# RNN then LSTM with residual adds, pipelined over four-step groups

A Trainium2 kernel in raw Bass, and a series of changes to it. Each change is traced through the code, then its result is given.

The kernel runs 128 time steps as 32 groups of four, in five overlapping stages: transpose `x`, form the RNN input product, run the RNN steps, form the LSTM input product, run the LSTM steps. Each engine walks the same `schedule`, with five unrolled iterations, a loop of two groups per trip and an unrolled tail; `at` carries the stage tests and the buffer parity. Input products split each operand into a high and a low F32R part and accumulate three products per `k` in one PSUM bank. The tensor engine does products and transposes, the vector engine adds and evacuations, the scalar engine activations and copies, gpsimd the residual adds, and the sync queue all DMAs. Hand-overs between engines are ordered by counting semaphores; inside the steps most awaited values are computed from `n`, `t` or both.

## The reference

~~~python
import numpy as np
import jax
import jax.numpy as jnp
def _softmax(x, axis=-1):
    return jax.nn.softmax(x, axis=axis)
def _gelu(x):
    return jax.nn.gelu(x, approximate=True)
def _silu(x):
    return jax.nn.silu(x)
def _sigmoid(x):
    return jax.nn.sigmoid(x)
def _layernorm(x, axis=-1, eps=1e-05):
    m = jnp.mean(x, axis=axis, keepdims=True)
    v = jnp.var(x, axis=axis, keepdims=True)
    return (x - m) / jnp.sqrt(v + eps)
def _scatter_add(tgt, idx, src, axis=0):
    return tgt.at[idx].add(src)
def _segment_sum(src, seg, n):
    return jax.ops.segment_sum(src, seg, n)
kernel_name = 'mk_cond_resid_d2_seqx_r2_a05498'
def setup_inputs(seed: int=0):
    np.random.seed(seed)
    _w = jnp.asarray
    def _rec_inputs():
        import jax
        import jax.numpy as jnp
        _rk = jax.random.key(seed)
        x = -0.000125 + 0.9999 * jax.random.normal(jax.random.fold_in(_rk, 1), (32, 128, 512), jnp.float32)
        _lenS = 128 - jax.random.randint(jax.random.fold_in(_rk, 7), (32,), 0, max(1, 128 // 4) + 1, jnp.int32)
        _lenS2 = 128 - jax.random.randint(jax.random.fold_in(_rk, 8), (32,), 0, max(1, 128 // 4) + 1, jnp.int32)
        cond_1024 = -0.00493535 + 1.00056 * jax.random.normal(jax.random.fold_in(_rk, 11), (32, 512), jnp.float32)
        return (x, cond_1024)
    x, cond_1024 = _rec_inputs()
    def _L0_cond_setup():
        import jax, jax.numpy as jnp
        import numpy as np
        N, T, D, H = (64, 256, 512, 512)
        key = jax.random.key(seed)
        k1, k2, k3, k4 = jax.random.split(key, 4)
        x = jax.random.normal(k1, (N, T, D), dtype=jnp.float32)
        h0 = jax.random.normal(k2, (N, H), dtype=jnp.float32)
        Wx = jax.random.normal(k3, (D, H), dtype=jnp.float32) / np.sqrt(D)
        Wh = jax.random.normal(k4, (H, H), dtype=jnp.float32) / np.sqrt(H)
        b = jnp.zeros((H,), dtype=jnp.float32)
        return {'x': x, 'h0': h0, 'Wx': Wx, 'Wh': Wh, 'b': b}
    _L0_cond_all = _L0_cond_setup()
    _L0_cond_in = {k: v for k, v in _L0_cond_all.items() if k in ('Wx', 'Wh', 'b')}
    del _L0_cond_all
    def _L1_cond_setup():
        import jax, jax.numpy as jnp
        import numpy as np
        import math
        N, T, D, H = (64, 256, 512, 512)
        key = jax.random.key(seed)
        k1, k2, k3, k4 = jax.random.split(key, 4)
        x = jax.random.normal(k1, (N, T, D), dtype=jnp.float32)
        h0 = jax.random.normal(k2, (N, H), dtype=jnp.float32)
        Wx = jax.random.normal(k3, (D, 4 * H), dtype=jnp.float32) / math.sqrt(D)
        Wh = jax.random.normal(k4, (H, 4 * H), dtype=jnp.float32) / math.sqrt(H)
        b = jnp.zeros((4 * H,), dtype=jnp.float32)
        return {'x': x, 'h0': h0, 'Wx': Wx, 'Wh': Wh, 'b': b}
    _L1_cond_all = _L1_cond_setup()
    _L1_cond_in = {k: v for k, v in _L1_cond_all.items() if k in ('Wx', 'Wh', 'b')}
    del _L1_cond_all
    return {'x': x, 'cond_1024': cond_1024, 'L0_cond_Wx': _L0_cond_in['Wx'], 'L0_cond_Wh': _L0_cond_in['Wh'], 'L0_cond_b': _L0_cond_in['b'], 'L1_cond_Wx': _L1_cond_in['Wx'], 'L1_cond_Wh': _L1_cond_in['Wh'], 'L1_cond_b': _L1_cond_in['b']}
def reference(x, cond_1024, L0_cond_Wx, L0_cond_Wh, L0_cond_b, L1_cond_Wx, L1_cond_Wh, L1_cond_b):
    import jax
    import jax.numpy as jnp
    def _L0_cond_ref(x, h0, Wx, Wh, b):
        import jax, jax.numpy as jnp
        import numpy as np
        N, T, D, H = (64, 256, 512, 512)
        xW = jnp.einsum('ntd,dh->nth', x, Wx) + b
        xW_t = jnp.swapaxes(xW, 0, 1)
        def step(prev_h, xw):
            next_h = jnp.tanh(prev_h @ Wh + xw)
            return (next_h, next_h)
        _, h_t = jax.lax.scan(step, h0, xW_t)
        return jnp.swapaxes(h_t, 0, 1)
    def _L1_cond_ref(x, h0, Wx, Wh, b):
        import jax, jax.numpy as jnp
        import numpy as np
        import math
        N, T, D, H = (64, 256, 512, 512)
        Hdim = h0.shape[1]
        xW = jnp.einsum('ntd,dg->ntg', x, Wx) + b
        def step(carry, xw_t):
            prev_h, prev_c = carry
            a = xw_t + prev_h @ Wh
            i = jax.nn.sigmoid(a[:, :Hdim])
            f = jax.nn.sigmoid(a[:, Hdim:2 * Hdim])
            o = jax.nn.sigmoid(a[:, 2 * Hdim:3 * Hdim])
            g = jnp.tanh(a[:, 3 * Hdim:])
            next_c = f * prev_c + i * g
            next_h = o * jnp.tanh(next_c)
            return ((next_h, next_c), next_h)
        c0 = jnp.zeros_like(h0)
        _, hs = jax.lax.scan(step, (h0, c0), jnp.swapaxes(xW, 0, 1))
        return jnp.swapaxes(hs, 0, 1)
    x = x + _L0_cond_ref(x, cond_1024, L0_cond_Wx, L0_cond_Wh, L0_cond_b)
    x = x + _L1_cond_ref(x, cond_1024, L1_cond_Wx, L1_cond_Wh, L1_cond_b)
    return x
_drawn_inputs = setup_inputs
def setup_inputs(seed=0):
    import zlib
    import numpy as np
    out = dict(_drawn_inputs(seed))
    spreads = {'L0_cond_b': (0.0, 0.1), 'L1_cond_b': (0.0, 0.295)}
    factors = {}
    for name, (base, spread) in spreads.items():
        noise = np.random.default_rng([zlib.crc32(name.encode()), seed]).standard_normal(out[name].shape)
        drawn = base * np.exp(spread * noise) if base else spread * noise
        out[name] = jnp.asarray(drawn.astype(out[name].dtype))
    for name, factor in factors.items():
        out[name] = (out[name] * factor).astype(out[name].dtype)
    return out
~~~

## The kernel

This version passes the check below.

~~~python
from contextlib import ExitStack
import concourse.bass as bass
from concourse import mybir
ALU = mybir.AluOpType
ACT = mybir.ActivationFunctionType
F32 = mybir.dt.float32
F32R = mybir.dt.float32r
P = 128
TG = 4
STAGES = 5
DMA = 16
def rnn_lstm_kernel(nc, x, h0, WxR, WhR, bR, WxL, WhL, bL, out):
    B, T, D = x.shape
    H = WhR.shape[0]
    J = H // P
    G = WhL.shape[1] // H
    GU = G * P
    NG = T // TG
    assert D == H and B * J == P and TG * B == P and J == TG and GU == 512
    ctx = ExitStack()
    with ctx:
        def sb(name, shape, dt=F32):
            return ctx.enter_context(nc.sbuf_tensor(name, shape, dt))
        def bank(name):
            return ctx.enter_context(nc.psum_tensor(name, [P, 512], F32))
        def sem(name):
            return ctx.enter_context(nc.semaphore(name))
        wxl_hi = sb("wxl_hi", [P, J, G * H], F32R)
        wxl_lo = sb("wxl_lo", [P, J, G * H], F32R)
        whl = sb("whl", [P, J, G * H])
        wxr_hi = sb("wxr_hi", [P, J, H], F32R)
        wxr_lo = sb("wxr_lo", [P, J, H], F32R)
        whr = sb("whr", [P, J, H])
        bias_l = sb("bias_l", [P, J, G, P])
        bias_r = sb("bias_r", [P, H])
        ident = sb("ident", [P, P])
        x_rows = sb("x_rows", [P, D])
        xT_hi = sb("xT_hi", [P, J, P], F32R)
        xT_lo = sb("xT_lo", [P, J, P], F32R)
        xT = sb("xT", [P, J, TG, B])
        yT = sb("yT", [P, J, TG, B])
        yT_hi = sb("yT_hi", [P, J, P], F32R)
        yT_lo = sb("yT_lo", [P, J, P], F32R)
        xr_sliced = sb("xr_sliced", [P, TG, P])
        xl_sliced = [sb("xl_sliced0", [P, TG, GU]), sb("xl_sliced1", [P, TG, GU])]
        x_sliced = sb("x_sliced", [P, TG, P])
        y_sliced = [sb("y_sliced0", [P, TG, P]), sb("y_sliced1", [P, TG, P])]
        result = sb("result", [P, TG, P])
        h0_sliced = sb("h0_sliced", [P, P])
        pre_r = sb("pre_r", [P, P])
        h_r = sb("h_r", [P, P])
        hT_r = sb("hT_r", [P, J, B])
        pre_l = sb("pre_l", [P, GU])
        gates = sb("gates", [P, GU])
        fc = sb("fc", [P, P])
        ig = sb("ig", [P, P])
        c = sb("c", [P, P])
        tanh_c = sb("tanh_c", [P, P])
        h_l = sb("h_l", [P, P])
        hT_l = sb("hT_l", [P, J, B])
        stage = xl_sliced
        ps_l = bank("ps_l")
        ps_r = bank("ps_r")
        ps_tr = bank("ps_tr")
        ps_tl = bank("ps_tl")
        ps_xt = bank("ps_xt")
        ps_xr = bank("ps_xr")
        ps_xl = [bank("ps_xl0"), bank("ps_xl1")]
        s_h0 = sem("h0_loaded")
        s_wxr = sem("wxr_loaded")
        s_whr = sem("whr_loaded")
        s_wxl = [sem("wxl_loaded0"), sem("wxl_loaded1")]
        s_whl = sem("whl_loaded")
        s_bias_r = sem("bias_r_loaded")
        s_bias_l = sem("bias_l_loaded")
        s_ident0 = sem("ident_zeroed")
        s_ident = sem("ident_ready")
        s_c0 = sem("c_zeroed")
        w_hi = sem("weights_high")
        w_split = sem("weights_split")
        x_rows_in = sem("x_rows_in")
        x_sliced_in = sem("x_sliced_in")
        x_T = sem("x_transposed")
        xT_high = sem("xT_high")
        xT_split = sem("xT_split")
        xT_whole = sem("xT_whole")
        xr_mm = sem("xr_product")
        xr_out = sem("xr_evacuated")
        rnn_mm = sem("rnn_product")
        rnn_pre = sem("rnn_preactivation")
        rnn_h = sem("rnn_h")
        rnn_T = sem("rnn_h_transposed")
        rnn_hT = sem("rnn_hT")
        y_done = sem("y_step")
        yT_done = sem("yT_step")
        yT_high = sem("yT_high")
        yT_split = sem("yT_split")
        xl_mm = sem("xl_product")
        xl_out = sem("xl_evacuated")
        lstm_mm = sem("lstm_product")
        lstm_pre = sem("lstm_preactivation")
        lstm_act = sem("lstm_activation")
        lstm_fc = sem("lstm_products_of_c")
        lstm_c = sem("lstm_c")
        lstm_h = sem("lstm_h")
        lstm_T = sem("lstm_h_transposed")
        lstm_hT = sem("lstm_hT")
        out_done = sem("out_step")
        stored = sem("out_stored")
        FIRST_FULL, LAST_FULL = STAGES, NG - 2
        def schedule(eng, step):
            for n in range(FIRST_FULL):
                step(n, n)
            assert (LAST_FULL + 1 - FIRST_FULL) % 2 == 0
            with eng.Fori(FIRST_FULL, LAST_FULL, 2) as n:
                step(n, FIRST_FULL)
                step(n + 1, FIRST_FULL + 1)
            for n in range(LAST_FULL + 1, NG + STAGES - 1):
                step(n, n)
        def works(at, stage_of):
            return 0 <= at - stage_of < NG
        def wait(eng, s, value):
            if not (isinstance(value, int) and value <= 0):
                eng.wait_ge(s, value)
        def sliced_dram(t, first):
            v = t.rearrange("b t (j u) -> j b t u", j=J)
            return [v[j, :, bass.ds(first, TG), :] for j in range(J)]
        block = ctx.enter_context(nc.Block())
        @block.sync
        def _(sp):
            def load_x_rows(group):
                src = x[:, bass.ds(group * TG, TG), :].rearrange("b t d -> t b d")
                sp.dma_start(x_rows[:, :], src).then_inc(x_rows_in, DMA)
            def load_x_sliced(group):
                for j, src in enumerate(sliced_dram(x, group * TG)):
                    sp.dma_start(x_sliced[j * B:(j + 1) * B, :, :], src).then_inc(x_sliced_in, DMA)
            def load_wxl(k):
                sp.dma_start(stage[(k + 1) % 2][:, :, :].rearrange("p a n -> p (a n)"),
                             WxL[k * P:(k + 1) * P, :]).then_inc(s_wxl[k % 2], DMA)
            def store(group):
                sp.wait_ge(out_done, TG * (group + 1))
                for j, dst in enumerate(sliced_dram(out, group * TG)):
                    sp.dma_start(dst, result[j * B:(j + 1) * B, :, :]).then_inc(stored, DMA)
            load_x_rows(0)
            for j in range(J):
                sp.dma_start(h0_sliced[j * B:(j + 1) * B, :], h0[:, j * P:(j + 1) * P]).then_inc(s_h0, DMA)
            sp.dma_start(stage[0][:, :, :], WxR.rearrange("(k p) n -> p k n", p=P)).then_inc(s_wxr, DMA)
            sp.dma_start(whr[:, :, :], WhR.rearrange("(k p) n -> p k n", p=P)).then_inc(s_whr, DMA)
            sp.dma_start(bias_r[:, :], bass.AP(tensor=bR.tensor, offset=0, ap=[[0, P], [1, H]])).then_inc(s_bias_r, DMA)
            for j in range(J):
                sp.dma_start(bias_l[:, j, :, :], bass.AP(tensor=bL.tensor, offset=j * P, ap=[[0, P], [H, G], [1, P]])
                             ).then_inc(s_bias_l, DMA)
            load_wxl(0)
            sp.wait_ge(w_split, 1)
            load_wxl(1)
            sp.dma_start(whl[:, :, :], WhL.rearrange("(k p) n -> p k n", p=P)).then_inc(s_whl, DMA)
            def body(n, at):
                if at == 2:
                    for k in (2, 3):
                        sp.wait_ge(w_split, k)
                        load_wxl(k)
                if works(at, 1):
                    wait(sp, y_done, (n - 1) * TG)
                    load_x_sliced(n - 1)
                if works(at, 4):
                    store(n - 4)
                if works(at + 1, 0):
                    sp.wait_ge(x_T, J * (n + 1))
                    load_x_rows(n + 1)
            schedule(sp, body)
            sp.wait_ge(stored, DMA * J * NG)
        def per_step(step):
            def body(n, at):
                for t in range(TG):
                    step(n, at, t)
            return body
        @block.gpsimd
        def _(pool):
            nc.gpsimd.memset(ident[:, :], 0.0).then_inc(s_ident0, 1)
            pool.wait_ge(s_ident0, 1)
            nc.gpsimd.affine_select(out=ident[:, :], in_=ident[:, :], compare_op=ALU.not_equal, fill=1.0, base=0,
                                    pattern=[[-1, P]], channel_multiplier=1).then_inc(s_ident, 1)
            def step(n, at, t):
                if works(at, 4):
                    s = (n - 4) * TG + t
                    if t == 0:
                        wait(pool, stored, DMA * J * (n - 4))
                    pool.wait_ge(lstm_h, s + 1)
                    nc.gpsimd.tensor_tensor(result[:, t, :], y_sliced[at % 2][:, t, :], h_l[:, :], ALU.add).then_inc(out_done, 1)
                if works(at, 2):
                    s = (n - 2) * TG + t
                    if t == 0:
                        pool.wait_ge(x_sliced_in, DMA * J * (n - 1))
                    if works(at, 4):
                        pool.wait_ge(out_done, (n - 4) * TG + t + 1)
                    pool.wait_ge(rnn_h, s + 1)
                    nc.gpsimd.tensor_tensor(y_sliced[at % 2][:, t, :], x_sliced[:, t, :], h_r[:, :], ALU.add).then_inc(y_done, 1)
                    if t == 0:
                        pool.wait_ge(xT_whole, n - 1)
                        wait(pool, yT_split, n - 2)
                    pool.wait_ge(rnn_hT, s + 2)
                    nc.gpsimd.tensor_tensor(yT[:, :, t, :], xT[:, :, t, :], hT_r[:, :, :], ALU.add).then_inc(yT_done, 1)
                if t == TG - 1:
                    if works(at, 1):
                        pool.wait_ge(xT_split, n)
                        if works(at, 2):
                            pool.wait_ge(yT_done, (n - 1) * TG)
                        nc.gpsimd.tensor_tensor(xT[:, :, :, :].rearrange("p k t b -> p (k t b)"),
                                                xT_hi[:, :, :].bitcast(F32).rearrange("p k m -> p (k m)"),
                                                xT_lo[:, :, :].bitcast(F32).rearrange("p k m -> p (k m)"),
                                                ALU.add).then_inc(xT_whole, 1)
            schedule(pool, per_step(step))
        @block.scalar
        def _(act):
            def split_high(loaded, value, src, dst):
                act.wait_ge(loaded, value)
                nc.scalar.activation(dst, src, ACT.Copy).then_inc(w_hi, 1)
            split_high(s_wxr, DMA, stage[0][:, :, :], wxr_hi[:, :, :])
            act.wait_ge(rnn_T, 1)
            nc.scalar.activation(hT_r[:, :, :].rearrange("p k b -> p (k b)"), ps_tr[:, 0:P], ACT.Copy).then_inc(rnn_hT, 1)
            def step(n, at, t):
                if works(at, 4):
                    s = (n - 4) * TG + t
                    act.wait_ge(lstm_pre, 2 * s + 1)
                    nc.scalar.activation(gates[:, 0:2 * P], pre_l[:, 0:2 * P], ACT.Sigmoid).then_inc(lstm_act, 1)
                    act.wait_ge(lstm_pre, 2 * s + 2)
                    nc.scalar.activation(gates[:, 3 * P:GU], pre_l[:, 3 * P:GU], ACT.Tanh).then_inc(lstm_act, 1)
                    nc.scalar.activation(gates[:, 2 * P:3 * P], pre_l[:, 2 * P:3 * P], ACT.Sigmoid).then_inc(lstm_act, 1)
                    act.wait_ge(lstm_c, s + 1)
                    nc.scalar.activation(tanh_c[:, :], c[:, :], ACT.Tanh).then_inc(lstm_act, 1)
                if works(at, 2):
                    s = (n - 2) * TG + t
                    act.wait_ge(rnn_pre, s + 1)
                    wait(act, y_done, s)
                    nc.scalar.activation(h_r[:, :], pre_r[:, :], ACT.Tanh).then_inc(rnn_h, 1)
                    act.wait_ge(rnn_T, s + 2)
                    wait(act, yT_done, s)
                    nc.scalar.activation(hT_r[:, :, :].rearrange("p k b -> p (k b)"), ps_tr[:, 0:P],
                                         ACT.Copy).then_inc(rnn_hT, 1)
                if at == 2:
                    split_high(s_wxl[t % 2], DMA * (t // 2 + 1), stage[(t + 1) % 2][:, :, :].rearrange("p a n -> p (a n)"),
                               wxl_hi[:, t, :])
                if t == TG - 1:
                    if works(at, 2):
                        act.wait_ge(yT_done, (n - 1) * TG)
                        if works(at, 3):
                            act.wait_ge(xl_mm, (n - 2) * J)
                        nc.scalar.activation(yT_hi[:, :, :].rearrange("p k m -> p (k m)"),
                                             yT[:, :, :, :].rearrange("p k t b -> p (k t b)"), ACT.Copy).then_inc(yT_high, 1)
                    if works(at, 0):
                        act.wait_ge(x_T, (n + 1) * J)
                        if works(at, 1):
                            act.wait_ge(xT_whole, n)
                        nc.scalar.activation(xT_hi[:, :, :].rearrange("p k m -> p (k m)"), ps_xt[:, :],
                                             ACT.Copy).then_inc(xT_high, 1)
            schedule(act, per_step(step))
        @block.vector
        def _(dve):
            nc.vector.memset(c[:, :], 0.0).then_inc(s_c0, 1)
            def split_low(src, high, dst):
                return nc.vector.tensor_tensor(dst, src, high.bitcast(F32), ALU.subtract)
            dve.wait_ge(w_hi, 1)
            split_low(stage[0][:, :, :], wxr_hi[:, :, :], wxr_lo[:, :, :]).then_inc(w_split, 1)
            dve.wait_ge(rnn_hT, 1)
            nc.vector.tensor_copy(hT_l[:, :, :], hT_r[:, :, :]).then_inc(lstm_hT, 1)
            dve.wait_ge(s_bias_r, DMA)
            dve.wait_ge(s_bias_l, DMA * J)
            def step(n, at, t):
                if works(at, 4):
                    s = (n - 4) * TG + t
                    if at == 4 and t == 0:
                        dve.wait_ge(s_c0, 1)
                    if t == 0:
                        dve.wait_ge(xl_out, J * (n - 3))
                    dve.wait_ge(lstm_mm, s + 1)
                    for half in (0, 1):
                        cols = slice(half * 2 * P, (half + 1) * 2 * P)
                        nc.vector.tensor_tensor(pre_l[:, cols], ps_l[:, cols], xl_sliced[at % 2][:, t, cols],
                                                ALU.add).then_inc(lstm_pre, 1)
                    dve.wait_ge(lstm_act, 4 * s + 1)
                    nc.vector.tensor_tensor(fc[:, :], gates[:, P:2 * P], c[:, :], ALU.mult).then_inc(lstm_fc, 1)
                    dve.wait_ge(lstm_act, 4 * s + 2)
                    nc.vector.tensor_tensor(ig[:, :], gates[:, 0:P], gates[:, 3 * P:GU], ALU.mult).then_inc(lstm_fc, 1)
                    dve.wait_ge(lstm_fc, 2 * s + 2)
                    nc.vector.tensor_tensor(c[:, :], fc[:, :], ig[:, :], ALU.add).then_inc(lstm_c, 1)
                if works(at, 2):
                    s = (n - 2) * TG + t
                    if t == 0:
                        dve.wait_ge(xr_out, n - 1)
                    dve.wait_ge(rnn_mm, s + 1)
                    nc.vector.tensor_tensor(pre_r[:, :], ps_r[:, 0:P], xr_sliced[:, t, :], ALU.add).then_inc(rnn_pre, 1)
                if works(at, 4):
                    s = (n - 4) * TG + t
                    dve.wait_ge(lstm_act, 4 * s + 4)
                    wait(dve, out_done, s)
                    nc.vector.tensor_tensor(h_l[:, :], gates[:, 2 * P:3 * P], tanh_c[:, :], ALU.mult).then_inc(lstm_h, 1)
                    dve.wait_ge(lstm_T, s + 1)
                    nc.vector.tensor_copy(hT_l[:, :, :].rearrange("p k b -> p (k b)"), ps_tl[:, 0:P]).then_inc(lstm_hT, 1)
                if works(at, 3):
                    dve.wait_ge(xl_mm, (n - 3) * J + t + 1)
                    for q in range(TG):
                        rows = slice(q * B, (q + 1) * B)
                        done = nc.vector.tensor_tensor(
                            xl_sliced[(at - 3) % 2][t * B:(t + 1) * B, q, :], ps_xl[t % 2][rows, :],
                            bias_l[rows, t, :, :].rearrange("p g u -> p (g u)"), ALU.add)
                    done.then_inc(xl_out, 1)
                if at == 2:
                    dve.wait_ge(w_hi, t + 2)
                    split_low(stage[(t + 1) % 2][:, :, :].rearrange("p a n -> p (a n)"), wxl_hi[:, t, :],
                              wxl_lo[:, t, :]).then_inc(w_split, 1)
                if t == TG - 1:
                    if works(at, 1):
                        dve.wait_ge(xr_mm, n)
                        for q in range(TG):
                            for j in range(J):
                                rows, cols = slice(q * B, (q + 1) * B), slice(j * P, (j + 1) * P)
                                done = nc.vector.tensor_tensor(xr_sliced[j * B:(j + 1) * B, q, :], ps_xr[rows, cols],
                                                               bias_r[rows, cols], ALU.add)
                        done.then_inc(xr_out, 1)
                    if works(at, 2):
                        dve.wait_ge(yT_high, n - 1)
                        split_low(yT[:, :, :, :].rearrange("p k t b -> p (k t b)"),
                                  yT_hi[:, :, :].rearrange("p k m -> p (k m)"),
                                  yT_lo[:, :, :].rearrange("p k m -> p (k m)")).then_inc(yT_split, 1)
                    if works(at, 0):
                        dve.wait_ge(xT_high, n + 1)
                        split_low(ps_xt[:, :], xT_hi[:, :, :].rearrange("p k m -> p (k m)"),
                                  xT_lo[:, :, :].rearrange("p k m -> p (k m)")).then_inc(xT_split, 1)
            schedule(dve, per_step(step))
        @block.tensor
        def _(pe):
            def recurrent(ps, hT, w, cols):
                for k in range(J):
                    for j in range(J):
                        last = nc.tensor.matmul(ps[j * B:(j + 1) * B, 0:cols], hT[:, k, :], w(k, j),
                                                start=(k == 0), stop=(k == J - 1))
                return last
            def whr_slice(k, j):
                return whr[:, k, j * P:(j + 1) * P]
            def whl_slice(k, j):
                return whl[:, k, :].rearrange("p (g j u) -> p j g u", j=J, u=P)[:, j, :, :]
            def wxl_slice(w, k, j):
                return w[:, k, :].rearrange("p (g j u) -> p j g u", j=J, u=P)[:, j, :, :]
            def input_product(ps, hi, lo, w_high, w_low, k):
                nc.tensor.matmul(ps[:, :], hi, w_high, start=(k == 0), stop=False)
                nc.tensor.matmul(ps[:, :], lo, w_high, start=False, stop=False)
                return nc.tensor.matmul(ps[:, :], hi, w_low, start=False, stop=(k == J - 1))
            pe.wait_ge(s_ident, 1)
            pe.wait_ge(s_h0, DMA * J)
            nc.tensor.transpose(ps_tr[:, 0:P], h0_sliced[:, :], ident[:, :]).then_inc(rnn_T, 1)
            def step(n, at, t):
                if works(at, 4):
                    s = (n - 4) * TG + t
                    if at == 4 and t == 0:
                        pe.wait_ge(s_whl, DMA)
                    pe.wait_ge(lstm_hT, s + 1)
                    recurrent(ps_l, hT_l, whl_slice, GU).then_inc(lstm_mm, 1)
                if works(at, 2):
                    s = (n - 2) * TG + t
                    if at == 2 and t == 0:
                        pe.wait_ge(s_whr, DMA)
                    pe.wait_ge(rnn_hT, s + 1)
                    recurrent(ps_r, hT_r, whr_slice, P).then_inc(rnn_mm, 1)
                if works(at, 3):
                    if at == 3 and t == 0:
                        pe.wait_ge(w_split, 1 + J)
                    if t == 0:
                        pe.wait_ge(yT_split, n - 2)
                    if at > 3 or t >= 2:
                        pe.wait_ge(xl_out, (n - 3) * J + t - 1)
                    for k in (0, 1):
                        input_product(ps_xl[t % 2], yT_hi[:, k, :], yT_lo[:, k, :],
                                      wxl_slice(wxl_hi, k, t), wxl_slice(wxl_lo, k, t), k)
                if works(at, 2):
                    pe.wait_ge(rnn_h, s + 1)
                    nc.tensor.transpose(ps_tr[:, 0:P], h_r[:, :], ident[:, :]).then_inc(rnn_T, 1)
                if works(at, 3):
                    for k in (2, 3):
                        last = input_product(ps_xl[t % 2], yT_hi[:, k, :], yT_lo[:, k, :],
                                             wxl_slice(wxl_hi, k, t), wxl_slice(wxl_lo, k, t), k)
                    last.then_inc(xl_mm, 1)
                if works(at, 4):
                    pe.wait_ge(lstm_h, (n - 4) * TG + t + 1)
                    nc.tensor.transpose(ps_tl[:, 0:P], h_l[:, :], ident[:, :]).then_inc(lstm_T, 1)
                if works(at, 1):
                    if at == 1 and t == 0:
                        pe.wait_ge(w_split, 1)
                    if t == 0:
                        pe.wait_ge(xT_split, n)
                        wait(pe, xr_out, n - 1)
                    last = input_product(ps_xr, xT_hi[:, t, :], xT_lo[:, t, :], wxr_hi[:, t, :], wxr_lo[:, t, :], t)
                    if t == TG - 1:
                        last.then_inc(xr_mm, 1)
                if works(at, 0):
                    if t == 0:
                        pe.wait_ge(x_rows_in, DMA * (n + 1))
                        wait(pe, xT_split, n)
                    nc.tensor.transpose(ps_xt[:, t * P:(t + 1) * P], x_rows[:, t * P:(t + 1) * P], ident[:, :]
                                        ).then_inc(x_T, 1)
            schedule(pe, per_step(step))
_INS = ["x", "cond_1024", "L0_cond_Wx", "L0_cond_Wh", "L0_cond_b", "L1_cond_Wx", "L1_cond_Wh", "L1_cond_b"]
def kernel(**inputs):
    import numpy as np
    import concourse.bacc as bacc
    from concourse.bass_utils import run_bass_kernel_spmd
    nc = bacc.Bacc("TRN2", target_bir_lowering=False, num_devices=1)
    arrays, args = {}, []
    for name in _INS:
        a = np.ascontiguousarray(inputs[name])
        arrays[f"in_{name}"] = a
        args.append(nc.dram_tensor(f"in_{name}", a.shape, mybir.dt.from_np(a.dtype), kind="ExternalInput").ap())
    shape = inputs["x"].shape
    out = nc.dram_tensor("out_0", shape, F32, kind="ExternalOutput").ap()
    rnn_lstm_kernel(nc, *args, out)
    r = run_bass_kernel_spmd(nc, [arrays], core_ids=[0])
    return r.results[0]["out_0"]
~~~

## The check

Each version is built for the chip and then run in the instruction-level simulator with its race detector on. The run must end, and the outputs must be finite and agree with the reference within bounds. A version can fail by a data race (a PSUM bank conflict among them), a semaphore race, a deadlock, NaN or inf, wrong values, a read of memory that it has not written, or a refusal by the build. The simulator fills memory that was never written with NaN and refuses most reads of bytes that still belong to an earlier tile.

## Change 1, to the kernel above

~~~diff
--- before.py
+++ after.py
@@ -41,6 +41,7 @@
         yT = sb("yT", [P, J, TG, B])
         yT_hi = sb("yT_hi", [P, J, P], F32R)
         yT_lo = sb("yT_lo", [P, J, P], F32R)
+        xr_rows = sb("xr_rows", [P, H])
         xr_sliced = sb("xr_sliced", [P, TG, P])
         xl_sliced = [sb("xl_sliced0", [P, TG, GU]), sb("xl_sliced1", [P, TG, GU])]
         x_sliced = sb("x_sliced", [P, TG, P])
@@ -86,6 +87,7 @@
         xT_whole = sem("xT_whole")
         xr_mm = sem("xr_product")
         xr_out = sem("xr_evacuated")
+        xr_moved = sem("xr_moved")
         rnn_mm = sem("rnn_product")
         rnn_pre = sem("rnn_preactivation")
         rnn_h = sem("rnn_h")
@@ -180,6 +182,7 @@
             pool.wait_ge(s_ident0, 1)
             nc.gpsimd.affine_select(out=ident[:, :], in_=ident[:, :], compare_op=ALU.not_equal, fill=1.0, base=0,
                                     pattern=[[-1, P]], channel_multiplier=1).then_inc(s_ident, 1)
+            pool.wait_ge(s_bias_r, DMA)
             def step(n, at, t):
                 if works(at, 4):
                     s = (n - 4) * TG + t
@@ -209,6 +212,14 @@
                                                 xT_hi[:, :, :].bitcast(F32).rearrange("p k m -> p (k m)"),
                                                 xT_lo[:, :, :].bitcast(F32).rearrange("p k m -> p (k m)"),
                                                 ALU.add).then_inc(xT_whole, 1)
+                        pool.wait_ge(xr_out, n)
+                        if works(at, 2):
+                            pool.wait_ge(rnn_pre, (n - 1) * TG)
+                        for q in range(TG):
+                            for j in range(J):
+                                rows, cols = slice(q * B, (q + 1) * B), slice(j * P, (j + 1) * P)
+                                nc.gpsimd.tensor_tensor(xr_sliced[j * B:(j + 1) * B, q, :], xr_rows[rows, cols],
+                                                        bias_r[rows, cols], ALU.add).then_inc(xr_moved, 1)
             schedule(pool, per_step(step))
         @block.scalar
         def _(act):
@@ -241,6 +252,10 @@
                     split_high(s_wxl[t % 2], DMA * (t // 2 + 1), stage[(t + 1) % 2][:, :, :].rearrange("p a n -> p (a n)"),
                                wxl_hi[:, t, :])
                 if t == TG - 1:
+                    if works(at, 1):
+                        act.wait_ge(xr_mm, n)
+                        wait(act, xr_moved, J * TG * (n - 1))
+                        nc.scalar.activation(xr_rows[:, :], ps_xr[:, :], ACT.Copy).then_inc(xr_out, 1)
                     if works(at, 2):
                         act.wait_ge(yT_done, (n - 1) * TG)
                         if works(at, 3):
@@ -263,7 +278,6 @@
             split_low(stage[0][:, :, :], wxr_hi[:, :, :], wxr_lo[:, :, :]).then_inc(w_split, 1)
             dve.wait_ge(rnn_hT, 1)
             nc.vector.tensor_copy(hT_l[:, :, :], hT_r[:, :, :]).then_inc(lstm_hT, 1)
-            dve.wait_ge(s_bias_r, DMA)
             dve.wait_ge(s_bias_l, DMA * J)
             def step(n, at, t):
                 if works(at, 4):
@@ -286,7 +300,7 @@
                 if works(at, 2):
                     s = (n - 2) * TG + t
                     if t == 0:
-                        dve.wait_ge(xr_out, n - 1)
+                        dve.wait_ge(xr_moved, J * TG * (n - 1))
                     dve.wait_ge(rnn_mm, s + 1)
                     nc.vector.tensor_tensor(pre_r[:, :], ps_r[:, 0:P], xr_sliced[:, t, :], ALU.add).then_inc(rnn_pre, 1)
                 if works(at, 4):
@@ -309,14 +323,6 @@
                     split_low(stage[(t + 1) % 2][:, :, :].rearrange("p a n -> p (a n)"), wxl_hi[:, t, :],
                               wxl_lo[:, t, :]).then_inc(w_split, 1)
                 if t == TG - 1:
-                    if works(at, 1):
-                        dve.wait_ge(xr_mm, n)
-                        for q in range(TG):
-                            for j in range(J):
-                                rows, cols = slice(q * B, (q + 1) * B), slice(j * P, (j + 1) * P)
-                                done = nc.vector.tensor_tensor(xr_sliced[j * B:(j + 1) * B, q, :], ps_xr[rows, cols],
-                                                               bias_r[rows, cols], ALU.add)
-                        done.then_inc(xr_out, 1)
                     if works(at, 2):
                         dve.wait_ge(yT_high, n - 1)
                         split_low(yT[:, :, :, :].rearrange("p k t b -> p (k t b)"),
~~~

The change moves the `ps_xr` evacuation off the vector engine: the scalar engine copies it into `xr_rows`, and sixteen gpsimd adds per group put `bias_r` in and fill `xr_sliced`, counted by `xr_moved`. Two things are to be checked: whether `xr_rows` and `xr_sliced` are each rewritten only after their last readers finish, and whether the gpsimd adds can write partitions at `j * B` from inputs at `q * B`.

The scalar copy rewrites `xr_rows` behind `wait(act, xr_moved, J * TG * (n - 1))`, and each of the 16 adds per group increments `xr_moved`, so all 16(n - 1) earlier reads are complete. The adds rewrite `xr_sliced` behind `pool.wait_ge(rnn_pre, (n - 1) * TG)`; the vector engine's last read of group n - 2 brings `rnn_pre` to 4(n - 1). Both buffers are safe.

The adds follow the `xT_whole` add, which covers 128 partitions: Q7 core 2 writes partitions 32-47 of `xT`. At n = 1, q = 0, j = 1 the input rows are 0-31, so cores 0 and 1 work, and their output is partitions 32-63. The Trainium skill, *GPSIMD Engine Reference*, says that consecutive Pool instructions are no barrier between cores. The wait between, `pool.wait_ge(xr_out, n)`, leads back through `xr_mm` to `xT_split`, never to `xT_whole`.

Core 0 can therefore write partitions 32-47 while core 2 is still writing there.

Verdict: it fails with a data race.

Result: the version failed with a data race.

~~~text
RaceCondition: Serialization hazard (Pool instruction with Q7 core 2 writing SBUF partitions 32-47 then Pool instruction with Q7 core 0 writing SBUF partitions 32-47): the earlier instruction is Pool instruction #8 and engine Pool is only synchronized with Pool instructions through #7 when the current instruction issues; two Q7 cores both reading, or both writing, the same 16 SBUF partitions at the same time can corrupt data and hang the Pool engine (seen on trn2 hardware). Make the Pool engine wait for the earlier instruction's completion before it issues the current one.
Earlier instruction:
I-280 :  PL TensorTensor wait:S[xT_split]>=1 out=[dt.float32@xT_set:[[512, 128], [1, 512]]] in=[dt.float32@xT_hi_set:[[512, 128], [1, 512]], dt.float32@xT_lo_set:[[512, 128], [1, 512]]] op=AluOpType.add  update:S[xT_whole]++1
Current instruction:
[cut]
~~~

## Change 2, to the kernel above

~~~diff
--- before.py
+++ after.py
@@ -387,10 +387,12 @@
                         pe.wait_ge(w_split, 1)
                     if t == 0:
                         pe.wait_ge(xT_split, n)
-                        wait(pe, xr_out, n - 1)
-                    last = input_product(ps_xr, xT_hi[:, t, :], xT_lo[:, t, :], wxr_hi[:, t, :], wxr_lo[:, t, :], t)
-                    if t == TG - 1:
-                        last.then_inc(xr_mm, 1)
+                    wait(pe, xr_out, (n - 1) * J + t)
+                    for k in range(J):
+                        cols = slice(t * P, (t + 1) * P)
+                        last = input_product(ps_xr[:, cols], xT_hi[:, k, :], xT_lo[:, k, :],
+                                             wxr_hi[:, k, cols], wxr_lo[:, k, cols], k)
+                    last.then_inc(xr_mm, 1)
                 if works(at, 0):
                     if t == 0:
                         pe.wait_ge(x_rows_in, DMA * (n + 1))
~~~

The change makes the tensor engine compute `ps_xr` one 128-column slice per `t`, running all four `k` for each slice, with an `xr_out` wait and an `xr_mm` increment per slice. Two things are to be checked: whether the vector block's wait on `xr_mm` covers every column of `ps_xr` it reads, and whether the `xr_out` increments reach each value the tensor block waits for.

For each `t` the tensor block issues 12 matmuls into columns 128t to 128t + 127 of `ps_xr` and increments `xr_mm`, four times per group. The vector block still runs `dve.wait_ge(xr_mm, n)` once, then sixteen adds over all 512 columns. At n = 1 it waits for 1, which slice 0 alone supplies.

`xr_out` rises once per group, after those sixteen adds. At n = 1 the tensor block skips the wait at t = 0, whose value is 0, and at t = 1 waits for `xr_out` to be 1. Slice 1 thus cannot start before the adds end. The second add, q = 0 and j = 1, reads columns 128-255, which nothing has written; the `start` matmul of slice 0 puts no data there.

The `xr_out` counts hold a second fault. At t = 2 the tensor block would wait for 2 with `x_T` at 6, while the scalar engine needs `x_T` at 8 and the vector engine needs `xT_high` at 2. That circle closes only after the adds, so the unwritten read comes first.

Verdict: it reads memory that it has not written, or goes out of bounds.

Result: the version read memory that it had not written, or went out of bounds.

~~~text
RuntimeError: Attempt to read data for psum tensor ps_xr (id: 6) accessed memory that's uninitialized
~~~

## Change 3, to the kernel above

~~~diff
--- before.py
+++ after.py
@@ -95,8 +95,11 @@
         yT_done = sem("yT_step")
         yT_high = sem("yT_high")
         yT_split = sem("yT_split")
+        y_mid_ready = sem("y_new_to_mid")
+        y_shift = sem("y_mid_to_old")
         xl_mm = sem("xl_product")
         xl_out = sem("xl_evacuated")
+        xl_moved = sem("xl_moved")
         lstm_mm = sem("lstm_product")
         lstm_pre = sem("lstm_preactivation")
         lstm_act = sem("lstm_activation")
@@ -111,10 +114,8 @@
         def schedule(eng, step):
             for n in range(FIRST_FULL):
                 step(n, n)
-            assert (LAST_FULL + 1 - FIRST_FULL) % 2 == 0
-            with eng.Fori(FIRST_FULL, LAST_FULL, 2) as n:
+            with eng.Fori(FIRST_FULL, LAST_FULL + 1) as n:
                 step(n, FIRST_FULL)
-                step(n + 1, FIRST_FULL + 1)
             for n in range(LAST_FULL + 1, NG + STAGES - 1):
                 step(n, n)
         def works(at, stage_of):
@@ -129,8 +130,9 @@
         @block.sync
         def _(sp):
             def load_x_rows(group):
-                src = x[:, bass.ds(group * TG, TG), :].rearrange("b t d -> t b d")
-                sp.dma_start(x_rows[:, :], src).then_inc(x_rows_in, DMA)
+                for t in range(TG):
+                    src = x.rearrange("b t d -> t b d")[bass.ds(group * TG + t, 1), :, :]
+                    sp.dma_start(x_rows[t * B:(t + 1) * B, :], src.rearrange("t b d -> (t b) d")).then_inc(x_rows_in, DMA)
             def load_x_sliced(group):
                 for j, src in enumerate(sliced_dram(x, group * TG)):
                     sp.dma_start(x_sliced[j * B:(j + 1) * B, :, :], src).then_inc(x_sliced_in, DMA)
~~~

The change makes the `schedule` loop advance one group per iteration with `at` fixed at `FIRST_FULL`, splits the `x_rows` load into four DMAs, and declares three semaphores. Two things are to be checked: whether the tensor block's `x_rows_in` wait covers all four loads of its group, and whether the `at`-based indices of `y_sliced` and `xl_sliced` pick the buffer holding the right group in every iteration.

`load_x_rows` issues four DMAs, each ending in `.then_inc(x_rows_in, DMA)`, so a group adds 64. The tensor block still runs `pe.wait_ge(x_rows_in, DMA * (n + 1))`, which is 16 at n = 0 and 32 at n = 1. The n = 0 read is ordered by `pe.wait_ge(s_h0, DMA * J)`: the `h0` loads follow on the same queue, all eight loads span 32 partitions and so 16 engines, and an engine's increment lands only after its earlier writes.

At n = 1 the value 32 is already passed by group 0's 64. Group 1's loads are issued once `x_T` is 4, and the tensor block's other waits, `w_split` at 1 and `xT_split` at 1, do not depend on them. The transpose at t = 0 reads all 128 partitions of `x_rows` while those DMAs may be writing them.

The indices are wrong too. With `at` fixed at 5, `y_sliced[at % 2]` is always buffer 1, so n = 6 reads group 3 for group 2, and `xl_sliced` is written in buffer 0 but read from buffer 1. That starts inside the loop; the race comes at n = 1.

Verdict: it fails with a data race.

Result: the version failed with a data race.

~~~text
RaceCondition: Single-core race (core 0)
READ(x_rows) without proper synchronization with prior op WRITE(x_rows) that updates x_rows_in to 80, but this READ only waited on x_rows_in >= 64. The prior op is SDMA packets on HWDGE queue of SP (qSPDynamicHW) engines 0,1,2,3,4,5,6,7,8,9,10,11,12,13,14,15 (#18 on engine 0).
Prior Instruction I-72 :  SP DMACopy wait:S[x_transposed]>=4 out=[dt.float32@x_rows_set:[[512, 32], [1, 512]]] in=[dt.float32@in_x_set+2048:[[65536, 32], [1, 512]]] queue=qSPDynamicHW mode=Copy oob_is_err=True cce_op=AluOpType.bypass single_packet=False ant_dge_precooked=True  update:S[x_rows_in]+=16
[cut]
~~~

## Change 4, to the kernel above

~~~diff
--- before.py
+++ after.py
@@ -263,7 +263,6 @@
             split_low(stage[0][:, :, :], wxr_hi[:, :, :], wxr_lo[:, :, :]).then_inc(w_split, 1)
             dve.wait_ge(rnn_hT, 1)
             nc.vector.tensor_copy(hT_l[:, :, :], hT_r[:, :, :]).then_inc(lstm_hT, 1)
-            dve.wait_ge(s_bias_r, DMA)
             dve.wait_ge(s_bias_l, DMA * J)
             def step(n, at, t):
                 if works(at, 4):
~~~

The change removes the vector block's `dve.wait_ge(s_bias_r, DMA)` and leaves its wait on `s_bias_l` in place. Two things are to be checked: whether every vector add that reads `bias_r` is ordered after the completion of the DMA that fills it, and whether the full count on `s_bias_l` establishes that the `bias_r` DMA issued earlier on the same queue has landed.

The adds that read `bias_r` are the vector block's evacuations of `ps_xr` under `if works(at, 1):`, first reached at n = 1. They stand inside `step`, which the vector engine enters only after the prologue's `dve.wait_ge(s_bias_l, DMA * J)`. Every read of `bias_r` thus follows `s_bias_l` reaching 64, and the first place holds if 64 proves that `bias_r` has landed.

The sync block issues the `bias_r` DMA and then four `bias_l` DMAs, each adding 16 to `s_bias_l`, so 64 is the full count of all four. All five have 128 as the slowest dimension on both sides, which spreads each over the same 16 engines. The Trainium skill, *DMA: Bandwidth & Descriptors*, states that an engine's semaphore increment is a strongly ordered write that lands only after every earlier write from that engine.

On each engine the `bias_r` descriptors lie ahead of the `bias_l` ones in one ring. The count of 64 contains the increments of all 16 engines, so all 16 shares of `bias_r` are in SBUF before the first add reads them.

Verdict: it passes the check.

Result: the version passed the check.
